# A change to a kernel

A Trainium2 kernel in raw Bass. Each change is traced through the code before it is run; then its result is given, and at the end why.

## The inputs

From the reference program:

~~~python
kernel_name = 'mk_xattn_seq_d4_seqx_r8_858b66'
~~~

The reference program's inputs, by name, type and shape:

~~~text
x: float32 [1, 1024, 128]
ctx_1024: float32 [1, 6404, 128]
mask_1x1xSxS_bk0: bool [1, 1, 1024, 1024]
L0_xattn_attn_norm_w: float32 [128]
L0_xattn_to_qkv_w: float32 [128, 3072]
L0_xattn_to_out_w: float32 [1024, 128]
L0_xattn_persist_mem: float32 [16, 16, 64]
L0_xattn_mem_pool_norm_w: float32 [128]
L0_xattn_to_mem_tokens_w: float32 [128, 128]
L0_xattn_ff_norm_w: float32 [128]
L0_xattn_ff_w1: float32 [128, 682]
L0_xattn_ff_b1: float32 [682]
L0_xattn_ff_w2: float32 [341, 128]
L0_xattn_ff_b2: float32 [128]
L1_xattn_Wq: float32 [128, 128]
L1_xattn_bq: float32 [128]
L1_xattn_Wk: float32 [128, 128]
L1_xattn_bk: float32 [128]
L1_xattn_Wv: float32 [128, 128]
L1_xattn_bv: float32 [128]
L1_xattn_Wo: float32 [128, 128]
L1_xattn_bo: float32 [128]
L1_xattn_W1: float32 [128, 512]
L1_xattn_b1: float32 [512]
L1_xattn_W2: float32 [512, 128]
L1_xattn_b2: float32 [128]
L2_xattn_Wq: float32 [128, 128]
L2_xattn_Wk: float32 [128, 128]
L2_xattn_Wv: float32 [128, 128]
L2_xattn_Wo: float32 [128, 128]
L2_xattn_bo: float32 [128]
L2_xattn_ln_gamma: float32 [128]
L2_xattn_ln_beta: float32 [128]
L3_xattn_sa_wq: float32 [128, 128]
L3_xattn_sa_bq: float32 [128]
L3_xattn_sa_wk: float32 [128, 128]
L3_xattn_sa_bk: float32 [128]
L3_xattn_sa_wv: float32 [128, 128]
L3_xattn_sa_bv: float32 [128]
L3_xattn_sa_wo: float32 [128, 128]
L3_xattn_sa_bo: float32 [128]
L3_xattn_ca_wq: float32 [128, 128]
L3_xattn_ca_bq: float32 [128]
L3_xattn_ca_wk: float32 [128, 128]
L3_xattn_ca_bk: float32 [128]
L3_xattn_ca_wv: float32 [128, 128]
L3_xattn_ca_bv: float32 [128]
L3_xattn_ca_wo: float32 [128, 128]
L3_xattn_ca_bo: float32 [128]
L3_xattn_ff_w1: float32 [128, 512]
L3_xattn_ff_b1: float32 [512]
L3_xattn_ff_w2: float32 [512, 128]
L3_xattn_ff_b2: float32 [128]
L3_xattn_ln1_g: float32 [128]
L3_xattn_ln1_b: float32 [128]
L3_xattn_ln2_g: float32 [128]
L3_xattn_ln2_b: float32 [128]
L3_xattn_ln3_g: float32 [128]
L3_xattn_ln3_b: float32 [128]
~~~

## The kernel

This version passes the check below. Parts that the changes do not touch are left out, as marked.

~~~python
from contextlib import ExitStack
import numpy as np
import concourse.bass as bass
from concourse import mybir
F32 = mybir.dt.float32
BF16 = mybir.dt.bfloat16
U8 = mybir.dt.uint8
ACT = mybir.ActivationFunctionType
ALU = mybir.AluOpType
AX = mybir.AxisListType
P = 128
N = 1024
C = 128
H = 16
HD = C // H
M = 6404
TPI = 4
# ... lines 18 to 26 left out
RUN_ROW = [1 + HD * sum(K_RUNS[:p]) for p in range(NPART)]
NR = 1 + NTERM * HD
VC = 3 * HD + 1
QT = N // P
HALF = 512
# ... lines 32 to 37 left out
PAIR_OF_ONES = float(np.uint32(0x3F803F80).view(np.float32))
SCALE = 1.0 / np.sqrt(np.float32(HD))
DH = 64
SEG = 64
NEX = 32
WK = NEX + P
# ... lines 44 to 57 left out
class Core:
    def __init__(self, nc, ctx):
        self.nc = nc
        self.ctx = ctx
# ... lines 62 to 64 left out
        self.step_done = ctx.enter_context(nc.semaphore("step_done"))
        self.products = 0
        self.phase_sems = []
        self.arrived = {}
        self.steps = 0
    def name(self, text):
        self.count += 1
        return f"{text}_{self.count}"
def scope_tools(k, ctx):
    nc = k.nc
    def sb(text, shape, dt=F32):
        return ctx.enter_context(nc.sbuf_tensor(k.name(text), shape, dt))
    def ps(text, shape):
        return ctx.enter_context(nc.psum_tensor(k.name(text), shape, F32))
    def sem(text):
        k.phase_sems.append(ctx.enter_context(nc.semaphore(k.name(text))))
        return k.phase_sems[-1]
    return sb, ps, sem
def open_phase(k, ctx):
    used, k.phase_sems = k.phase_sems, []
    def clear():
        with k.nc.Block() as block:
            @block.gpsimd
# ... lines 88 to 94 stand in the diff
    with ExitStack() as ctx:
        sb, ps, sem = scope_tools(k, ctx)
        banks = [ps("product", [P, HALF]) for _ in range(4)]
        product_ready, bank_free = k.product_ready, k.bank_free
        base = k.products
        k.products += len(pieces)
        block = ctx.enter_context(nc.Block())
        @block.tensor
        def _(pe):
            for n, (rows, cols, pairs) in enumerate(pieces):
                if n >= 4:
                    pe.wait_ge(bank_free, base + n - 3)
                for i, (w, a) in enumerate(pairs):
                    mm = pe.matmul(banks[n % 4][0:rows, 0:cols], w, a, start=(i == 0), stop=(i == len(pairs) - 1))
                mm.then_inc(product_ready, 1)
        def take(eng):
            for n, (rows, cols, _) in enumerate(pieces):
                eng.wait_ge(product_ready, base + n + 1)
                evacuate(eng, n, banks[n % 4][0:rows, 0:cols]).then_inc(bank_free, 1)
        if beside_vector is not None:
            @block.vector
            def _(dve):
                beside_vector(dve)
        if beside is not None:
            @block.gpsimd
            def _(pool):
                beside(pool)
        if on == "vector":
            @block.vector
            def _(dve):
                take(dve)
        else:
            @block.scalar
            def _(act):
                take(act)
def steps(k, on, fns):
    nc = k.nc
    with ExitStack() as ctx:
        _, _, sem = scope_tools(k, ctx)
        step_done = k.step_done
        base = k.steps
        k.steps += len(fns)
        block = ctx.enter_context(nc.Block())
        def chain(eng):
            for n, f in enumerate(fns):
                if n:
                    eng.wait_ge(step_done, base + n)
                f(eng).then_inc(step_done, 1)
        if on == "vector":
            @block.vector
            def _(dve):
                chain(dve)
        else:
            @block.scalar
            def _(act):
                chain(act)
def halves(out_rows, w, a):
    return [(out_rows, HALF, [(w, a[:, c * HALF:(c + 1) * HALF])]) for c in range(2)]
def cols(a, n, w=HALF):
    return a[:, n * w:(n + 1) * w]
def rms_norm(k, x, w, out, squares, root, n=N):
    nc = k.nc
    width = min(n, HALF)
    parts = range(n // width)
    with ExitStack() as ctx:
        _, ps, sem = scope_tools(k, ctx)
        bank = [ps("mean", [P, HALF]) for _ in parts]
# ... lines 162 to 167 left out
        def _(pe):
            for c in parts:
                pe.wait_ge(squared, c + 1)
                pe.matmul(bank[c][:, 0:width], k.mean_w[:], cols(squares, c, width), start=True, stop=True)\
                  .then_inc(mean_ready, 1)
        @block.scalar
        def _(act):
            for c in parts:
                act.activation(cols(squares, c, width), cols(x, c, width), ACT.Square).then_inc(squared, 1)
            for c in parts:
                act.wait_ge(mean_ready, c + 1)
                act.activation(cols(root, c, width), bank[c][:, 0:width], ACT.Sqrt, bias=k.eps[:, 0:1])\
                   .then_inc(root_ready, 1)
        @block.vector
        def _(dve):
            for c in parts:
                dve.wait_ge(root_ready, c + 1)
                dve.reciprocal(cols(root, c, width), cols(root, c, width)).then_inc(inverted, 1)
                dve.wait_ge(inverted, c + 1)
                dve.scalar_tensor_tensor(out=cols(out, c, width), in0=cols(x, c, width), scalar=w,
                                         in1=cols(root, c, width), op0=ALU.mult, op1=ALU.mult)
def layer_norm(k, x, g, b, out, centred, root):
    nc = k.nc
    with ExitStack() as ctx:
        sb, ps, sem = scope_tools(k, ctx)
        bank = [ps("mean", [P, HALF]) for _ in range(2)]
        spread = [ps("variance", [P, HALF]) for _ in range(2)]
        squares = sb("squares", [P, N])
# ... lines 196 to 204 left out
        def _(pe):
            for c in range(2):
                pe.matmul(bank[c][:], k.mean_w[:], cols(x, c), start=True, stop=True).then_inc(mean_ready, 1)
            for c in range(2):
                pe.wait_ge(squared, c + 1)
                pe.matmul(spread[c][:], k.mean_w[:], cols(squares, c), start=True, stop=True)\
                  .then_inc(variance_ready, 1)
        @block.scalar
        def _(act):
            for c in range(2):
                act.wait_ge(centred_ready, c + 1)
                act.activation(cols(squares, c), cols(centred, c), ACT.Square).then_inc(squared, 1)
            for c in range(2):
                act.wait_ge(variance_ready, c + 1)
                act.activation(cols(root, c), spread[c][:], ACT.Sqrt, bias=k.eps[:, 1:2]).then_inc(root_ready, 1)
            for c in range(2):
                act.wait_ge(scaled, c + 1)
                act.activation(cols(out, c), cols(centred, c), ACT.Identity, bias=b, scale=g)
        @block.vector
        def _(dve):
            for c in range(2):
                dve.wait_ge(mean_ready, c + 1)
                dve.tensor_tensor(cols(centred, c), cols(x, c), bank[c][:], ALU.subtract).then_inc(centred_ready, 1)
            for c in range(2):
                dve.wait_ge(root_ready, c + 1)
                dve.reciprocal(cols(root, c), cols(root, c)).then_inc(inverted, 1)
                dve.wait_ge(inverted, c + 1)
                dve.wait_ge(squared, c + 1)
                dve.tensor_tensor(cols(centred, c), cols(centred, c), cols(root, c), ALU.mult).then_inc(scaled, 1)
def load_everything(k, d):
    nc = k.nc
    sb, _, _ = scope_tools(k, k.ctx)
    k.x = sb("x", [P, N])
# ... lines 238 to 241 left out
    k.ident = sb("ident", [P, P])
# ... lines 243 to 245 left out
    k.queries = sb("queries", [P, H * N], BF16)
    k.v = {n: k.vecs[:, i:i + 1] for i, n in enumerate(VECS)}
    k.w = {n: k.squares[:, i, :] for i, n in enumerate(SQUARES)}
    with ExitStack() as ctx:
# ... lines 250 to 254 left out
        def _(sp):
            for i, (dst, src) in enumerate([(k.x[:], d["x_t"]), (k.vecs[:], d["vecs"]), (k.ident[:], d["ident"]),
# ... lines 257 to 261 left out
        def _(dve):
# ... lines 263 to 265 left out
            dve.wait_ge(loaded[2], 16)
            dve.tensor_copy(k.ident_b[:], k.ident[:]).then_inc(constant, 1)
            dve.wait_ge(constant, 1)
def start_loads(k, named):
    with ExitStack() as ctx:
        for name, _, _ in named:
            k.arrived[name] = k.ctx.enter_context(k.nc.semaphore(k.name("arrived_" + name)))
        block = ctx.enter_context(k.nc.Block())
        @block.sync
        def _(sp):
            for name, dst, src in named:
                sp.dma_start(dst, src).then_inc(k.arrived[name], 16)
def await_loads(k, *names):
    with ExitStack() as ctx:
        block = ctx.enter_context(k.nc.Block())
        @block.sync
        def _(sp):
            for name in names:
                sp.wait_ge(k.arrived[name], 16)
def windowed_layer(k, d):
    sb, _, _ = scope_tools(k, k.ctx)
    ff0 = {"w_o": sb("w_o", [P, H * DH // P, C]), "w1": sb("w1", [P, 2 * DFF]), "w2": sb("w2", [P, 3, C]),
           "b1": sb("b1", [P, 6])}
    qp = k.queries[:].bitcast(F32).rearrange("p (h n) -> p h n", n=N)
# ... lines 290 to 298 stand in the diff
    gated_ffn(k, ff0, qp)
def windowed_projections(k, d, ff0, mask, qp, kp, v_tok, v_ext):
    nc = k.nc
    with ExitStack() as lctx:
        sb, _, _ = scope_tools(k, lctx)
        w_qkv = sb("w_qkv", [P, 3 * H * DH])
        w_swap = sb("w_swap", [P, 2 * H * DH])
        cos = sb("cos", [P, N])
        sin = sb("sin", [P, N])
        xn = sb("x_normed", [P, N])
# ... lines 309 to 321 stand in the diff
        await_loads(k, "w_qkv", "w_swap", "cos", "sin")
        project_rotary(k, w_qkv, w_swap, xn, cos, sin, qp, kp)
        await_loads(k, "context", "squares", "mask", "persist_k", "persist_v")
        linear(k, [(P, HALF, [(xn[:, P * t:P * (t + 1)],
                               w_qkv[:, 2 * H * DH + HALF * c:2 * H * DH + HALF * (c + 1)])])
                   for t in range(QT) for c in range(2)],
               lambda e, n, b: e.activation(v_tok[:, n // 2, HALF * (n % 2):HALF * (n % 2 + 1)], b, ACT.Copy),
# ... lines 329 to 341 stand in the diff
    with ExitStack() as ctx:
        sb, ps, sem = scope_tools(k, ctx)
        plain = [ps("plain", [P, HALF]) for _ in range(2)]
        swapped = [ps("swapped", [P, HALF]) for _ in range(2)]
        by_cos = sb("by_cos", [P, 2, HALF])
        by_sin = sb("by_sin", [P, 2, HALF])
        projected = sem("projected")
        turned = sem("turned")
        summed = sem("summed")
        block = open_phase(k, ctx)
        @block.tensor
        def _(pe):
            for n, (kind, p, c) in enumerate(jobs):
                if n >= 2:
                    pe.wait_ge(turned, 2 * (n - 1))
                o = kind * H * DH + P * p
                pe.matmul(plain[n % 2][:], w_qkv[:, o:o + P], cols(xn, c), start=True, stop=True)
                pe.matmul(swapped[n % 2][:], w_swap[:, o:o + P], cols(xn, c), start=True, stop=True)\
                    .then_inc(projected, 1)
        @block.vector
        def _(dve):
            for n, (kind, p, c) in enumerate(jobs):
                dve.wait_ge(projected, n + 1)
                if n >= 2:
                    dve.wait_ge(summed, n - 1)
                dve.tensor_tensor(by_cos[:, n % 2, :], plain[n % 2][:], cols(cos, c), ALU.mult).then_inc(turned, 1)
                dve.tensor_tensor(by_sin[:, n % 2, :], swapped[n % 2][:], cols(sin, c), ALU.mult).then_inc(turned, 1)
        @block.gpsimd
# ... lines 370 to 377 stand in the diff
        sb, ps, sem = scope_tools(k, ctx)
        score = ps("score", [P, QT, 256])
        pt_tok = ps("pt_tokens", [P, HALF])
        pt_ext = ps("pt_extra", [P, HALF])
# ... lines 382 to 393 stand in the diff
        exp_ready = sem("exp_ready")
        inv_ready = sem("inv_ready")
        probs_ready = sem("probs_ready")
        turned = sem("turned")
        turned_copied = sem("turned_copied")
        o_ready = sem("o_ready")
        o_copied = sem("o_copied")
        block = open_phase(k, ctx)
        @block.tensor
        def _(pe):
            def scores(h):
                r = slice(DH * (h % 2), DH * (h % 2 + 1))
                if h >= 1:
# ... lines 407 to 415 stand in the diff
                pe.wait_ge(probs_ready, h + 1)
# ... lines 417 to 425 stand in the diff
                pe.wait_ge(turned_copied, 2 * (n + 1))
                if h >= 2 and h % 2 == 0 and c == 0:
                    pe.wait_ge(o_copied, h // 2)
                for t in range(4):
# ... lines 430 to 437 stand in the diff
                    turn(s - 2, 0)
                if s < H:
                    scores(s)
                if s >= 2:
                    values(s - 2, 0)
                    turn(s - 2, 1)
                    values(s - 2, 1)
        @block.vector
        def _(dve):
            m3 = mask[:].unsqueeze(1).to_broadcast([P, QT, WK])
            def mask_and_maximum(h):
                dve.wait_ge(scores_ready, h + 1)
                if h >= 2:
                    dve.wait_ge(exp_ready, QT * (h - 1))
                dve.scalar_tensor_tensor(out=sm[:, h % 2, :, :], in0=score[:, :, 0:WK], scalar=float(DH) ** -0.5,
                                         in1=m3, op0=ALU.mult, op1=ALU.add).then_inc(masked_ready, 1)
                dve.wait_ge(masked_ready, h + 1)
                dve.tensor_reduce(nmax[:, h % 2, :], sm[:, h % 2, :, :], AX.X, ALU.max, negate=True)\
                   .then_inc(max_ready, 1)
            def normalise(h):
                dve.wait_ge(exp_ready, QT * (h + 1))
                dve.reciprocal(inv[:, h % 2, :], tot[:, h % 2, :]).then_inc(inv_ready, 1)
# ... lines 460 to 466 stand in the diff
                dve.tensor_copy(qp[:, p, 0:HALF], o_bank[0][:])
                dve.tensor_copy(qp[:, p, HALF:N], o_bank[1][:]).then_inc(o_copied, 1)
            for s in range(H + 3):
                if s >= 4 and s % 2 == 0:
                    pair_out((s - 4) // 2)
                if s < H:
                    mask_and_maximum(s)
                if 1 <= s <= H:
                    normalise(s - 1)
        @block.scalar
        def _(act):
            def exps(h):
                act.wait_ge(max_ready, h + 1)
                if h >= 1:
                    act.wait_ge(probs_ready, h)
                for t in range(QT):
                    act.activation(pr[:, t, :], sm[:, h % 2, t, :], ACT.Exp, bias=nmax[:, h % 2, t:t + 1],
                                   accum_out=tot[:, h % 2, t:t + 1]).then_inc(exp_ready, 1)
            def copies(h, c):
                n = 2 * h + c
                act.wait_ge(turned, n + 1)
# ... lines 488 to 494 stand in the diff
                if s <= H:
                    exps(s - 1)
                if s >= 2:
                    copies(s - 2, 1)
def gated_ffn(k, ff0, o_pairs):
    nc = k.nc
    with ExitStack() as lctx:
        sb, _, _ = scope_tools(k, lctx)
        w_o, w1, w2, b1 = (ff0[n] for n in ("w_o", "w1", "w2", "b1"))
        t1, t2, xn = sb("t1", [P, N]), sb("t2", [P, N]), sb("x_normed", [P, N])
        gate = sb("gate", [P, 3, N])
        gated = sb("gated", [P, 3, N])
        await_loads(k, "w_o", "w1", "w2", "b1")
        linear(k, [(P, HALF, [(w_o[:, p, :], o_pairs[:, p, HALF * c:HALF * (c + 1)]) for p in range(H // 2)])
                   for c in range(2)],
               lambda e, n, b: e.tensor_tensor(cols(k.x, n), b, cols(k.x, n), ALU.add),
               beside=lambda pool: pool.memset(k.key_ring[:].bitcast(F32), 0.0))
        rms_norm(k, k.x[:], k.v["L0_xattn_ff_norm_w"], xn[:], t1[:], t2[:])
        jobs = [(g, c) for g in range(3) for c in range(2)]
        linear(k, [(FFT[g][1], HALF, [(w1[:, DFF + FFT[g][0]:DFF + FFT[g][0] + FFT[g][1]], cols(xn, c))])
                   for g, c in jobs],
               lambda e, n, b: e.activation(gate[0:b.shape[0], jobs[n][0], HALF * jobs[n][1]:HALF * (jobs[n][1] + 1)],
                                            b, ACT.Silu, bias=b1[0:b.shape[0], 3 + jobs[n][0]:4 + jobs[n][0]]),
               on="scalar", beside=lambda pool: pool.memset(k.queries[:].bitcast(F32), 0.0))
        linear(k, [(FFT[g][1], HALF, [(w1[:, FFT[g][0]:FFT[g][0] + FFT[g][1]], cols(xn, c))]) for g, c in jobs],
               lambda e, n, b: e.scalar_tensor_tensor(
# ... lines 521 to 523 left out
                   op0=ALU.add, op1=ALU.mult),
               beside=lambda pool: pool.memset(k.key_ring[0:1, :].bitcast(F32), PAIR_OF_ONES))
        linear(k, [(P, HALF, [(w2[0:FFT[g][1], g, :], gated[0:FFT[g][1], g, HALF * c:HALF * (c + 1)]) for g in range(3)])
                   for c in range(2)],
               lambda e, n, b: e.scalar_tensor_tensor(out=cols(k.x, n), in0=b, scalar=k.v["L0_xattn_ff_b2"],
                                                      in1=cols(k.x, n), op0=ALU.add, op1=ALU.add))
def query_terms(k, src, w, bias, qb, q_parts, zero_row):
    nc = k.nc
    with ExitStack() as ctx:
        sb, ps, sem = scope_tools(k, ctx)
        bank = [ps("q_product", [P, HALF]) for _ in range(2)]
        qf = sb("q", [P, N])
        rest = sb("q_rest", [P, N])
        part = [sb("q_part", [P, N], BF16) for _ in range(NPART)]
# ... lines 538 to 547 left out
        def _(pe):
            for c in range(2):
                pe.matmul(bank[c][:], w, cols(src, c), start=True, stop=True).then_inc(projected, 1)
        @block.scalar
        def _(act):
            for c in range(2):
                act.wait_ge(scaled, c + 1)
                act.activation(cols(part[0], c), cols(qf, c), ACT.Copy).then_inc(high, 1)
            for c in range(2):
                act.wait_ge(rest_ready, c + 1)
                act.activation(cols(part[1], c), cols(rest, c), ACT.Copy).then_inc(middle, 1)
        @block.vector
        def _(dve):
            for c in range(2):
                dve.wait_ge(projected, c + 1)
                if bias is None:
                    dve.tensor_scalar(cols(qf, c), bank[c][:], float(SCALE), None, ALU.mult).then_inc(scaled, 1)
                else:
                    dve.tensor_scalar(cols(qf, c), bank[c][:], bias, float(SCALE), ALU.add, ALU.mult)\
                       .then_inc(scaled, 1)
            for c in range(2):
                dve.wait_ge(high, c + 1)
                dve.tensor_tensor(cols(rest, c), cols(qf, c), cols(part[0], c), ALU.subtract).then_inc(rest_ready, 1)
            for c in range(2):
                dve.wait_ge(middle, c + 1)
                dve.tensor_tensor(cols(part[2], c), cols(rest, c), cols(part[1], c), ALU.subtract).then_inc(low, 1)
# ... lines 574 to 586 left out
def key_value_terms(k, src, tk, ni, wk, bk, wv, bv_row, k_parts, vb, pad):
    nc = k.nc
    cw = TPI * tk
    with ExitStack() as ctx:
        sb, ps, sem = scope_tools(k, ctx)
# ... lines 592 to 635 left out
        def _(pe):
            for c in range(ni):
# ... lines 638 to 642 left out
                for t in range(TPI):
                    o = cw * c + tk * t
                    mm = pe.matmul(vps[c % 2][0:tk, C * t:C * (t + 1)], src[:, o:o + tk], wv, start=True, stop=True)
                mm.then_inc(v_product, 1)
        @block.scalar
        def _(act):
            def middle_values(c):
                act.wait_ge(v_rest, c + 1)
                act.activation(v_slot(c, HD + 1), split4(vr[0:tk, c % 2, :]), ACT.Copy).then_inc(v_mid, 1)
            for c in range(ni):
# ... lines 653 to 656 left out
                if bk is None:
                    act.activation(kf[:, b, 0:cw], kps[b][:, 0:cw], ACT.Copy).then_inc(k_out, 1)
# ... lines 659 to 663 left out
                act.activation(kpart[:, 0, b, 0:cw], kf[:, b, 0:cw], ACT.Copy).then_inc(k_high, 1)
                act.wait_ge(v_out, c + 1)
                act.activation(v_slot(c, 0), split4(vf[0:tk, b, :]), ACT.Copy).then_inc(v_high, 1)
# ... lines 667 to 670 left out
        def _(dve):
# ... lines 672 to 677 left out
            for c in range(ni):
# ... lines 679 to 683 left out
                dve.tensor_tensor(vf[0:tk, b, :], vps[b][0:tk, :], vbias[0:tk].rearrange("p t n -> p (t n)"), ALU.add)\
# ... lines 685 to 711 left out
    if pad:
        last = vb[0:tk, :, TPI * ni - 1, :]
        steps(k, "vector", [lambda e: e.tensor_scalar(last, last, k.last_rows[0:tk, :], None, ALU.mult)])
def wide_attention(k, tk, ni, kb, qb, vb, k_parts, o_raw, o_whole=None, mask=None):
    nc = k.nc
    split_tiles = QT if o_whole is None else QT - WHOLE
    dve_cols = HALF - (QT - split_tiles) * P
    cw = TPI * tk
    nk = cw * ni
    with ExitStack() as ctx:
        sb, ps, sem = scope_tools(k, ctx)
# ... lines 723 to 726 left out
        pr = sb("probs", [P, 2 * TPI, HALF])
        pr_low = sb("probs_low", [P, 2 * TPI, HALF], BF16)
        mx = sb("chunk_max", [P, 2 * ni * QT])
        nmax = sb("neg_max", [P, QT], BF16)
# ... lines 731 to 751 left out
        pr_words = pr[:].bitcast(BF16).rearrange("p s (n two) -> p s n two", two=2)
# ... lines 753 to 773 left out
        def _(sp):
            def load(h, at):
                for p, run_length in enumerate(K_RUNS):
                    rows = RUN_ROW[p]
                    sp.dma_start(kb[rows:rows + HD * run_length, bass.ds(at, nk)],
# ... lines 779 to 802 left out
        def _(pe):
            def max_chunk(h, i, n0, units):
                kof = pe.snap((h % KRING) * MP + i * cw)
                qof = pe.snap(h * N)
                for u in units:
# ... lines 808 to 810 left out
                    for v in range(2):
                        t = 2 * u + v
                        out = mx_bank[u % 2][:, v, 0:cw]
                        mm = pe.matmul(out, qb[:, bass.ds(qof + t * P, P)], kb[:, bass.ds(kof, cw)],
                                       start=True, stop=mask is None)
                        if mask is not None:
                            mm = pe.matmul(out, k.ident_b[:], mask[0][:, bass.ds(i * cw + t * nk, cw)],
                                           start=False, stop=True)
                    mm.then_inc(max_scores, 1)
            def values(tile, slot, placed, first_tile=False, last_tile=False):
# ... lines 821 to 824 left out
                if o_whole is not None:
                    pe.wait_ge(v_placed, placed)
                    pe.matmul(small[32:32 + WV, 0:WHOLE * P], v_now[0:tk, slot, :],
                              pr[0:tk, 2 * slot + 1, dve_cols:HALF], start=first_tile, stop=last_tile)
                for t in range(split_tiles):
# ... lines 830 to 832 left out
                    pe.matmul(out, high(half, a, a + P), v, start=(first_tile and t == 0), stop=False,
                              skip_group_check=True)
                    mm = pe.matmul(out, pr_low[0:tk, half, a:a + P], v, start=False, stop=last_tile,
                                   skip_group_check=True)
                mm.then_inc(tile_used, 1)
            def turn_max(h, part):
# ... lines 839 to 841 left out
                for t in range(4):
                    mm = pe.matmul(small[0:1, P * t:P * (t + 1)], nmax[:, 4 * part + t:4 * part + t + 1], k.ident_b[:],
                                   start=True, stop=True)
                mm.then_inc(max_turned, 1)
            def body(h, i, first, last, ahead):
                g = pe.snap(h * ni + i) if not (isinstance(h, int) and isinstance(i, int)) else h * ni + i
                kof = pe.snap((h % KRING) * MP + i * cw)
                qof = pe.snap(h * N)
                if first:
                    pe.wait_ge(max_in_q, 2 * h + 2)
                for j in range(TPI):
                    for c in range(2):
# ... lines 854 to 856 left out
                        mm = pe.matmul(sc_bank[c][0:tk, :], kb[:, bass.ds(kof + j * tk, tk)],
                                       qb[:, bass.ds(qof + c * HALF, HALF)], start=True, stop=mask is None)
                        if mask is not None:
                            mm = pe.matmul(sc_bank[c][0:tk, :], k.ident_b[:],
                                           mask[1][:, bass.ds((i * TPI + j) * N + c * HALF, HALF)],
                                           start=False, stop=True)
                        mm.then_inc(scores_ready, 1)
# ... lines 864 to 888 left out
        def _(act):
            def max_into_queries(h, part):
                act.wait_ge(max_turned, 2 * h + part + 1)
                act.activation(qb[0:1, bass.ds(h * N + part * HALF, HALF)], small[0:1, :], ACT.Copy)\
                   .then_inc(max_in_q, 1)
            def place_values(h, i, g, pair, first):
# ... lines 895 to 900 left out
                act.activation(v_now[0:tk, 2 * pair:2 * pair + 2, :].rearrange("p t c -> p (t c)"),
                               v_whole[0:tk].rearrange("p s t c -> p (s t c)")[:, bass.ds(at, 2 * WV)], ACT.Copy)\
                   .then_inc(v_placed, 1)
            def body(h, i, first, last, ahead):
                g = h * ni + i
                g = g if isinstance(g, int) else act.snap(g)
                for j in range(TPI):
# ... lines 908 to 910 left out
                    for c in range(2):
# ... lines 912 to 914 left out
                        act.activation(pr[0:tk, 2 * j + c, :], sc_bank[c][0:tk, :], ACT.Exp).then_inc(exp_ready, 1)
# ... lines 916 to 921 left out
        def _(pool):
            def whole_values(h):
# ... lines 924 to 932 left out
                pool.tensor_tensor(w, v[:, :, HD + 1:2 * HD + 1], v[:, :, 2 * HD + 1:VC], ALU.add).then_inc(v_middle, 1)
                pool.wait_ge(v_middle, h + 1)
                pool.tensor_tensor(w, w, v[:, :, 0:HD], ALU.add).then_inc(v_ready, 1)
            if o_whole is not None:
                pool.memset(v_whole[0:tk, :, 0:TPI * ni - 1, HD:WV], 1.0)
                pool.tensor_copy(v_whole[0:tk, :, TPI * ni - 1, HD:WV],
                                 k.last_rows[0:tk].unsqueeze(1).to_broadcast([tk, 2, 1])).then_inc(v_ready, 1)
                whole_values(0)
            def body(h, i, first, last, ahead):
# ... lines 942 to 946 left out
                for j in range(TPI):
                    pool.wait_ge(exp_ready, 2 * TPI * g + 2 * j + 1)
                    pool.tensor_tensor(pr_low[0:tk, 2 * j, 0:mine], pr[0:tk, 2 * j, 0:mine], high(2 * j, 0, mine),
# ... lines 950 to 952 left out
        def _(dve):
            def take_max(n, slot, i, u):
                dve.wait_ge(max_scores, n + 1)
                dve.tensor_reduce(mx[:, bass.ds(slot * (ni * QT) + i * QT + 2 * u, 2)], mx_bank[u % 2][:, :, 0:cw],
                                  AX.X, ALU.max).then_inc(max_taken, 1)
            def head_maximum(h, taken):
# ... lines 959 to 962 left out
                dve.tensor_reduce(nmax[:], mx[:, bass.ds(slot * (ni * QT), ni * QT)].rearrange("p (i t) -> p t i", t=QT),
                                  AX.X, ALU.max, negate=True).then_inc(head_max, 1)
            def take_acc(h):
                dve.wait_ge(tile_used, (h + 1) * (TPI * ni))
                copy = dve.tensor_copy(o_raw[:, bass.ds(h * (QT * VC), split_tiles * VC)], acc[:, 0:split_tiles * VC])
# ... lines 968 to 972 left out
            def low_part(tiles_before, slot, of_last_head=False):
                dve.wait_ge(exp_ready, 2 * tiles_before + 2)
                if of_last_head:
                    half, a = 2 * slot, HALF // 2
                    dve.tensor_tensor(pr_low[0:tk, half, a:HALF], pr[0:tk, half, a:HALF], high(half, a, HALF),
                                      ALU.subtract)
                half = 2 * slot + 1
                dve.tensor_tensor(pr_low[0:tk, half, 0:dve_cols], pr[0:tk, half, 0:dve_cols], high(half, 0, dve_cols),
# ... lines 981 to 1002 left out
def normalised_output(k, o_raw, out_t, o_whole=None, any_key=None):
    nc = k.nc
    split_tiles = QT if o_whole is None else QT - WHOLE
    with ExitStack() as lctx:
        sb, _, _ = scope_tools(k, lctx)
        o = sb("o", [P, H, split_tiles, HD])
        oq = sb("o_query_major", [P, split_tiles, C])
        inv = sb("inverse", [P, H, split_tiles])
        v = o_raw[:].rearrange("p (h t c) -> p h t c", h=H, t=QT)[:, :, 0:split_tiles, :]
# ... lines 1012 to 1016 left out
        if any_key is not None:
            seen = any_key[:].unsqueeze(1).to_broadcast([P, H, QT])
            fns.append(lambda e: e.tensor_tensor(total, total, seen, ALU.mult))
        fns.append(lambda e: e.reciprocal(inv[:], total))
        if any_key is not None:
            fns.append(lambda e: e.tensor_tensor(inv[:], inv[:], seen, ALU.mult))
        fns += [
            lambda e: e.tensor_tensor(o[:], v[:, :, :, HD + 1:2 * HD + 1], v[:, :, :, 2 * HD + 1:VC], ALU.add),
            lambda e: e.tensor_tensor(o[:], o[:], v[:, :, :, 0:HD], ALU.add),
            lambda e: e.tensor_tensor(oq[:].rearrange("p t (h d) -> p h t d", h=H), o[:],
                                      inv[:].unsqueeze(3).to_broadcast([P, H, split_tiles, HD]), ALU.mult)]
        steps(k, "vector", fns)
        with ExitStack() as ctx:
            _, ps, sem = scope_tools(k, ctx)
            bank = [ps("turned", [P, HALF]) for _ in range(2)]
            turned = sem("turned")
# ... lines 1033 to 1036 left out
            if o_whole is not None:
                @block.sync
                def _(sp):
                    sp.dma_start(totals[:], o_whole[:, HD:WV, :].to_broadcast([H, HD, WHOLE * P]))\
# ... lines 1041 to 1043 left out
                def _(dve):
# ... lines 1045 to 1047 left out
                    dve.tensor_tensor(out_t[:, split_tiles * P:N], sums[:], totals[:], ALU.mult)
            @block.tensor
            def _(pe):
                for t in range(split_tiles):
                    pe.transpose(bank[t // 4][:, P * (t % 4):P * (t % 4 + 1)], oq[:, t, :], k.ident[:])\
                      .then_inc(turned, 1)
            @block.scalar
            def _(act):
                for c in range(2):
                    tiles = min(4, split_tiles - 4 * c)
                    act.wait_ge(turned, 4 * c + tiles)
                    act.activation(out_t[:, HALF * c:HALF * c + P * tiles], bank[c][:, 0:P * tiles], ACT.Copy)\
                       .then_inc(copied, 1)
def ffn(k, x_in, w1_d, b1_d, w2_d, b2, gelu):
    nc = k.nc
    with ExitStack() as lctx:
        sb, _, _ = scope_tools(k, lctx)
# ... lines 1065 to 1067 left out
        hid = sb("hidden", [P, FF // P, N])
# ... lines 1069 to 1081 left out
        linear(k, [(P, HALF, [(w1[:, P * g:P * (g + 1)], cols(x_in, c))]) for g, c in jobs],
               lambda e, n, b: e.activation(hid[:, jobs[n][0], HALF * jobs[n][1]:HALF * (jobs[n][1] + 1)], b, fn,
                                            bias=b1[:, jobs[n][0]:jobs[n][0] + 1]), on="scalar")
        linear(k, [(P, HALF, [(w2[:, g, :], hid[:, g, HALF * c:HALF * (c + 1)]) for g in range(FF // P)])
                   for c in range(2)],
               lambda e, n, b: e.scalar_tensor_tensor(out=cols(k.x, n), in0=b, scalar=b2, in1=cols(k.x, n),
                                                      op0=ALU.add, op1=ALU.add))
def project_residual(k, o_t, w, b):
    linear(k, halves(P, w, o_t), lambda e, n, bank: e.scalar_tensor_tensor(
        out=cols(k.x, n), in0=bank, scalar=b, in1=cols(k.x, n), op0=ALU.add, op1=ALU.add))
def program(nc, d, out):
    with ExitStack() as ctx:
        k = Core(nc, ctx)
        q_parts = nc.dram_tensor("q_parts", [H, NPART, HD, N], BF16).ap()
        k_parts = nc.dram_tensor("k_parts", [H, NPART, HD, MP], BF16).ap()
        k_self = nc.dram_tensor("k_self", [H, NPART, HD, N], BF16).ap()
        zero_row = nc.dram_tensor("zero_row", [1, H * N], BF16).ap()
# ... lines 1099 to 1101 left out
        sb, _, _ = scope_tools(k, ctx)
        kb = k.key_ring
        qb = k.queries
        o_raw = sb("o_raw", [P, H * QT * VC])
        hn = sb("normed", [P, N])
# ... lines 1107 to 1129 left out
        with ExitStack() as c2:
            s2 = scope_tools(k, c2)[0]
            t1, t2 = s2("t1", [P, N]), s2("t2", [P, N])
            layer_norm(k, k.x[:], v["L2_xattn_ln_gamma"], v["L2_xattn_ln_beta"], k.x[:], t1[:], t2[:])
            layer_norm(k, k.x[:], v["L3_xattn_ln1_g"], v["L3_xattn_ln1_b"], hn[:], t1[:], t2[:])
        with ExitStack() as c2:
            s2 = scope_tools(k, c2)[0]
            m_qk = s2("mask_query_key", [P, QT * N], BF16)
            m_kq = s2("mask_key_query", [P, QT * N], BF16)
            any_key = s2("any_key", [P, QT])
            with ExitStack() as c3:
                sbm, _, sem = scope_tools(k, c3)
                raw = sbm("mask_bytes", [P, 2, QT, N], U8)
                loaded = [sem("loaded") for _ in range(2)]
                turned = sem("turned")
# ... lines 1145 to 1150 left out
                def _(dve):
                    for i, m in enumerate((m_qk, m_kq)):
                        dve.wait_ge(loaded[i], 16)
                        dve.tensor_scalar(m[:].rearrange("p (t n) -> p t n", t=QT), raw[:, i], -1.0, BIG,
                                          ALU.add, ALU.mult).then_inc(turned, 1)
                    dve.tensor_reduce(any_key[:], raw[:, 0], AX.X, ALU.max).then_inc(turned, 1)
            vb = s2("values", [P, H, QT, VC], BF16)
# ... lines 1158 to 1160 left out
            wide_attention(k, P, 2, kb, qb, vb, k_self, o_raw, mask=(m_qk, m_kq))
            normalised_output(k, o_raw, o_t, any_key=any_key)
        project_residual(k, o_t, k.w["L3_xattn_sa_wo"], v["L3_xattn_sa_bo"])
        with ExitStack() as c2:
            s2 = scope_tools(k, c2)[0]
            t1, t2 = s2("t1", [P, N]), s2("t2", [P, N])
            layer_norm(k, k.x[:], v["L3_xattn_ln2_g"], v["L3_xattn_ln2_b"], hn[:], t1[:], t2[:])
        attend("L3_xattn_", hn, ("ca_wq", "ca_wk", "ca_wv"), v["L3_xattn_ca_bq"], v["L3_xattn_ca_bk"], d["bv_ca"])
        project_residual(k, o_t, k.w["L3_xattn_ca_wo"], v["L3_xattn_ca_bo"])
        with ExitStack() as c2:
            s2 = scope_tools(k, c2)[0]
            t1, t2 = s2("t1", [P, N]), s2("t2", [P, N])
            layer_norm(k, k.x[:], v["L3_xattn_ln3_g"], v["L3_xattn_ln3_b"], hn[:], t1[:], t2[:])
        ffn(k, hn, d["ff_w1_3"], d["ff_b1_3"], d["ff_w2_3"], v["L3_xattn_ff_b2"], gelu=False)
        with ExitStack() as c3:
            _, _, sem = scope_tools(k, c3)
            written = sem("written")
            block = open_phase(k, c3)
            @block.sync
            def _(sp):
                sp.dma_start(out, k.x[:]).then_inc(written, 16)
                sp.wait_ge(written, 16)
def host_layout(inp):
    c = np.ascontiguousarray
    ctx = inp["ctx_1024"][0]
    qkv = inp["L0_xattn_to_qkv_w"]
    swap = np.arange(2 * H * DH) ^ 1
    inv = (1.0 / 10000.0 ** (np.arange(0, DH, 2, dtype=np.float32) / np.float32(DH))).astype(np.float32)
    ang = np.repeat(np.arange(N, dtype=np.float32)[:, None] * inv[None, :], 2, axis=1)
    sign = np.where(np.arange(DH) % 2 == 0, -1.0, 1.0).astype(np.float32)
# ... lines 1191 to 1196 stand in the diff
    b1_tiles = np.zeros((P, 6), np.float32)
    for s in range(2):
        for g, (o, w) in enumerate(FFT):
            b1_tiles[0:w, 3 * s + g] = b1[s * DFF + o:s * DFF + o + w]
    w2 = np.zeros((3 * P, C), np.float32)
    w2[0:DFF] = inp["L0_xattn_ff_w2"]
    turned = ("L2_xattn_Wq", "L2_xattn_Wk", "L2_xattn_Wv", "L2_xattn_Wo")
    return {
        "x_t": c(inp["x"][0].T), "ctx_t": c(np.concatenate([ctx, ctx[0:MP - M]]).T),
        "vecs": c(np.stack([inp[n] for n in VECS], axis=1)),
        "squares": c(np.stack([inp[n].T if n in turned else inp[n] for n in SQUARES])),
        "ident": np.eye(P, dtype=np.float32),
        "last_rows": (np.arange(P) < LAST_VALID).astype(np.float32)[:, None],
        "w_qkv": c(qkv), "w_swap": c(qkv[:, 0:2 * H * DH][:, swap]),
        "cos": c(np.tile(np.cos(ang).T, (2, 1)).astype(np.float32)),
# ... lines 1212 to 1218 stand in the diff
        "ff_w1_1": c(inp["L1_xattn_W1"]), "ff_b1_1": c(inp["L1_xattn_b1"].reshape(FF // P, P).T),
        "ff_w2_1": c(inp["L1_xattn_W2"]),
        "ff_w1_3": c(inp["L3_xattn_ff_w1"]), "ff_b1_3": c(inp["L3_xattn_ff_b1"].reshape(FF // P, P).T),
        "ff_w2_3": c(inp["L3_xattn_ff_w2"]),
        "mask_qk": c(mask), "mask_kq": c(mask.T),
    }
def kernel(**inputs):
    import concourse.bacc as bacc
    from concourse.bass_utils import run_bass_kernel_spmd
    nc = bacc.Bacc("TRN2", target_bir_lowering=False, num_devices=1)
    arrays = host_layout({n: np.asarray(a) for n, a in inputs.items()})
    d = {n: nc.dram_tensor(f"in_{n}", a.shape, mybir.dt.from_np(a.dtype), kind="ExternalInput").ap()
         for n, a in arrays.items()}
    out = nc.dram_tensor("out_t", (C, N), F32, kind="ExternalOutput").ap()
    program(nc, d, out)
    r = run_bass_kernel_spmd(nc, [{f"in_{n}": a for n, a in arrays.items()}], core_ids=[0])
    return np.ascontiguousarray(r.results[0]["out_t"].T)[None]
~~~

## The check

Each version is built for the chip and then run in the instruction-level simulator with its race detector on. The run must end, and the outputs must be finite and agree with the reference within bounds. A version can fail by a data race, a semaphore race, a deadlock, NaN or inf, wrong values, a read of memory that it has not written, or a refusal by the build. The simulator fills memory that was never written with NaN and refuses most reads of bytes that still belong to an earlier tile.

## Change 1, to the kernel above

~~~diff
--- before.py
+++ after.py
@@ -88,7 +88,7 @@
             def _(pool):
                 for s in used:
                     pool.sem_clear(s)
-    ctx.callback(clear)
+    ctx.push(lambda t, e, tb: (print("ORIG", repr(e)[:600], __import__("traceback").format_tb(tb)[-2:]) if e else clear()) and False)
     return ctx.enter_context(k.nc.Block())
 def linear(k, pieces, evacuate, on="vector", beside=None, beside_vector=None):
     nc = k.nc
@@ -290,9 +290,9 @@
     with ExitStack() as lctx:
         sb, _, _ = scope_tools(k, lctx)
         mask = sb("window_mask", [P, WK])
-        kp = sb("k_pairs", [P, H // 2, NEX + N])
+        kp = sb("k_pairs", [P, H // 2, QT, WK])
         v_tok = sb("v_tokens", [P, QT, H * DH])
-        v_ext = sb("v_extra", [NEX, H * DH])
+        v_ext = sb("v_extra", [P, H * DH])
         windowed_projections(k, d, ff0, mask, qp, kp, v_tok, v_ext)
         windowed_attention(k, qp, kp, v_tok, v_ext, mask)
     k.key_ring = scope_tools(k, k.ctx)[0]("key_ring", [P, KRING * MP], BF16)
@@ -309,13 +309,14 @@
         t1 = sb("t1", [P, N])
         t2 = sb("t2", [P, N])
         pool = sb("pooled", [P, 4])
-        mem_tok = sb("mem_token", [P, 16])
+        mem_tok = sb("mem_token", [P, P // NEX, NEX])
+        persist_k = sb("persist_k", [P, H // 2, 16])
         start_loads(k, [
             ("w_qkv", w_qkv[:], d["w_qkv"]), ("w_swap", w_swap[:], d["w_swap"]), ("cos", cos[:], d["cos"]),
             ("sin", sin[:], d["sin"]), ("context", k.ctx_t[:], d["ctx_t"]),
             ("squares", k.squares[:], d["squares"].rearrange("w p n -> p w n")),
-            ("mask", mask[:], d["window_mask"]), ("persist_k", kp[:, :, 16:NEX], d["persist_k"]),
-            ("persist_v", v_ext[16:NEX, :], d["persist_v"]),
+            ("mask", mask[:], d["window_mask"]), ("persist_k", persist_k[:], d["persist_k"]),
+            ("persist_v", v_ext[:], d["persist_v"]),
             ("w_o", ff0["w_o"][:], d["w_out0"].rearrange("(p r) n -> r p n", r=P)), ("w1", ff0["w1"][:], d["ff_w1_0"]),
             ("w2", ff0["w2"][:], d["ff_w2_0"].rearrange("(g r) n -> r g n", r=P)), ("b1", ff0["b1"][:], d["ff_b1_0"])])
         rms_norm(k, k.x[:], k.v["L0_xattn_attn_norm_w"], xn[:], t1[:], t2[:])
@@ -329,13 +330,17 @@
                on="scalar", beside_vector=lambda dve: dve.reduce_sum(pool[:, 0:1], k.ctx_t[:, 0:M], AX.X))
         steps(k, "vector", [lambda e: e.tensor_scalar(pool[:, 1:2], pool[:, 0:1], 1.0 / M, None, ALU.mult)])
         rms_norm(k, pool[:, 1:2], k.v["L0_xattn_mem_pool_norm_w"], pool[:, 0:1], pool[:, 2:3], pool[:, 3:4], n=1)
+        steps(k, "vector", [lambda e: e.memset(mem_tok[:], 0.0)])
         linear(k, [(P, 1, [(k.w["L0_xattn_to_mem_tokens_w"], pool[:, 0:1])])],
-               lambda e, n, b: e.tensor_copy(mem_tok[:], b.to_broadcast([P, 16])))
-        linear(k, [(P, 16, [(w_qkv[:, H * DH + P * p:H * DH + P * (p + 1)], mem_tok[:])]) for p in range(H // 2)],
-               lambda e, n, b: e.tensor_copy(kp[:, n, 0:16], b))
-        linear(k, [(16, HALF, [(mem_tok[:], w_qkv[:, 2 * H * DH + HALF * c:2 * H * DH + HALF * (c + 1)])])
-                   for c in range(2)],
-               lambda e, n, b: e.tensor_copy(v_ext[0:16, HALF * n:HALF * (n + 1)], b))
+               lambda e, n, b: e.tensor_copy(mem_tok[:, :, 0:16], b.unsqueeze(2).to_broadcast([P, P // NEX, 16])))
+        linear(k, [(P, 16, [(w_qkv[:, H * DH + P * p:H * DH + P * (p + 1)], mem_tok[:, 0, 0:16])])
+                   for p in range(H // 2)],
+               lambda e, n, b: e.tensor_copy(kp[:, n, :, 0:16], b.unsqueeze(1).to_broadcast([P, QT, 16])),
+               beside=lambda g: g.tensor_copy(kp[:, :, :, 16:NEX],
+                                              persist_k[:].unsqueeze(2).to_broadcast([P, H // 2, QT, 16])))
+        linear(k, [(P, HALF, [(mem_tok[:].rearrange("p a b -> p (a b)"),
+                               w_qkv[:, 2 * H * DH + HALF * c:2 * H * DH + HALF * (c + 1)])]) for c in range(2)],
+               lambda e, n, b: e.tensor_tensor(cols(v_ext, n), b, cols(v_ext, n), ALU.add))
 def project_rotary(k, w_qkv, w_swap, xn, cos, sin, qp, kp):
     nc = k.nc
     jobs = [(kind, p, c) for p in range(H // 2) for kind in range(2) for c in range(2)]
@@ -370,8 +375,12 @@
         def _(pool):
             for n, (kind, p, c) in enumerate(jobs):
                 pool.wait_ge(turned, 2 * (n + 1))
-                out = qp[:, p, HALF * c:HALF * (c + 1)] if kind == 0 else kp[:, p, NEX + HALF * c:NEX + HALF * (c + 1)]
-                pool.tensor_tensor(out, by_cos[:, n % 2, :], by_sin[:, n % 2, :], ALU.add).then_inc(summed, 1)
+                if kind == 0:
+                    out, parts = cols(qp[:, p, :], c), (by_cos[:, n % 2, :], by_sin[:, n % 2, :])
+                else:
+                    out = kp[:, p, 4 * c:4 * (c + 1), NEX:WK]
+                    parts = [x[:, n % 2, :].rearrange("p (t n) -> p t n", n=P) for x in (by_cos, by_sin)]
+                pool.tensor_tensor(out, parts[0], parts[1], ALU.add).then_inc(summed, 1)
 def windowed_attention(k, qp, kp, v_tok, v_ext, mask):
     nc = k.nc
     with ExitStack() as ctx:
@@ -382,12 +391,13 @@
         o_bank = [ps("o", [P, HALF]) for _ in range(2)]
         sm = sb("masked", [P, 2, QT, WK])
         pr = sb("probs", [P, QT, WK])
-        pn = sb("probs_normed", [P, 2, QT, WK])
+        pn = sb("probs_normed", [P, 2, QT, P])
+        pn_ext = sb("probs_normed_extra", [P, 2, QT, NEX])
         nmax = sb("neg_max", [P, 2, QT])
         tot = sb("total", [P, 2, QT])
         inv = sb("inverse", [P, 2, QT])
         ptt = sb("pt_tokens_s", [P, 2, HALF])
-        pte = sb("pt_extra_s", [NEX, 2, HALF])
+        pte = sb("pt_extra_s", [P, 2, P])
         scores_ready = sem("scores_ready")
         masked_ready = sem("masked_ready")
         max_ready = sem("max_ready")
@@ -407,9 +417,7 @@
                     pe.wait_ge(masked_ready, h)
                 for t in range(QT):
                     q = qp[r, h // 2, P * t:P * (t + 1)]
-                    pe.matmul(score[:, t, 0:NEX], q, kp[r, h // 2, 0:NEX], start=True, stop=True)
-                    mm = pe.matmul(score[:, t, NEX:WK], q, kp[r, h // 2, NEX + P * t:NEX + P * (t + 1)],
-                                   start=True, stop=True)
+                    mm = pe.matmul(score[:, t, 0:WK], q, kp[r, h // 2, t, :], start=True, stop=True)
                 mm.then_inc(scores_ready, 1)
             def turn(h, c):
                 n = 2 * h + c
@@ -417,9 +425,9 @@
                 if n >= 1:
                     pe.wait_ge(turned_copied, 2 * n)
                 for t in range(4):
-                    pe.transpose(pt_tok[:, P * t:P * (t + 1)], pn[:, h % 2, 4 * c + t, NEX:WK], k.ident[:])
-                    mm = pe.transpose(pt_ext[0:NEX, P * t:P * (t + 1)], pn[:, h % 2, 4 * c + t, 0:NEX], k.ident[:])
-                mm.then_inc(turned, 1)
+                    pe.transpose(pt_tok[:, P * t:P * (t + 1)], pn[:, h % 2, 4 * c + t, :], k.ident[:])
+                pe.transpose(pt_ext[:, 0:P], pn_ext[:, h % 2, 4 * c:4 * c + 4, :].rearrange("p t n -> p (t n)"),
+                             k.ident[:]).then_inc(turned, 1)
             def values(h, c):
                 rows = slice(DH * (h % 2), DH * (h % 2 + 1))
                 n = 2 * h + c
@@ -430,8 +438,8 @@
                     out = o_bank[c][rows, P * t:P * (t + 1)]
                     pe.matmul(out, v_tok[:, 4 * c + t, DH * h:DH * (h + 1)], ptt[:, n % 2, P * t:P * (t + 1)],
                               start=True, stop=False)
-                    mm = pe.matmul(out, v_ext[:, DH * h:DH * (h + 1)], pte[:, n % 2, P * t:P * (t + 1)],
-                                   start=False, stop=True)
+                    r = slice(NEX * t, NEX * (t + 1))
+                    mm = pe.matmul(out, v_ext[r, DH * h:DH * (h + 1)], pte[r, n % 2, :], start=False, stop=True)
                 mm.then_inc(o_ready, 1)
             for s in range(H + 2):
                 if s >= 2:
@@ -460,7 +468,9 @@
                 dve.wait_ge(inv_ready, h + 1)
                 if h >= 2:
                     dve.wait_ge(turned, 2 * (h - 1))
-                dve.tensor_tensor(pn[:, h % 2, :, :], pr[:], inv[:, h % 2, :].unsqueeze(2).to_broadcast([P, QT, WK]),
+                weight = inv[:, h % 2, :].unsqueeze(2)
+                dve.tensor_tensor(pn[:, h % 2, :, :], pr[:, :, NEX:WK], weight.to_broadcast([P, QT, P]), ALU.mult)
+                dve.tensor_tensor(pn_ext[:, h % 2, :, :], pr[:, :, 0:NEX], weight.to_broadcast([P, QT, NEX]),
                                   ALU.mult).then_inc(probs_ready, 1)
             def pair_out(p):
                 dve.wait_ge(o_ready, 4 * (p + 1))
@@ -488,7 +498,7 @@
                 if n >= 2:
                     act.wait_ge(o_ready, n - 1)
                 act.activation(ptt[:, n % 2, :], pt_tok[:], ACT.Copy).then_inc(turned_copied, 1)
-                act.activation(pte[:, n % 2, :], pt_ext[0:NEX, :], ACT.Copy).then_inc(turned_copied, 1)
+                act.activation(pte[:, n % 2, :], pt_ext[:, 0:P], ACT.Copy).then_inc(turned_copied, 1)
             for s in range(1, H + 2):
                 if s >= 2:
                     copies(s - 2, 0)
@@ -1191,6 +1201,8 @@
     qi, ki = np.arange(P)[:, None], np.arange(P)[None, :]
     window = np.where((qi >= ki) & (qi // SEG == ki // SEG), 0.0, -BIG).astype(np.float32)
     pm = inp["L0_xattn_persist_mem"]
+    persist_v = np.zeros((P // NEX, 2, 16, H * DH), np.float32)
+    persist_v[:, 1] = pm.transpose(1, 0, 2).reshape(16, H * DH)
     mask = inp["mask_1x1xSxS_bk0"][0, 0]
     pad_rows = lambda a, n: np.concatenate([a, np.zeros((n - a.shape[0],) + a.shape[1:], a.dtype)])
     b1 = inp["L0_xattn_ff_b1"]
@@ -1212,7 +1224,7 @@
         "sin": c(np.tile((np.sin(ang) * sign).T, (2, 1)).astype(np.float32)),
         "window_mask": c(np.concatenate([np.zeros((P, NEX), np.float32), window], axis=1)),
         "persist_k": c(pm.reshape(H // 2, 2, 16, DH).transpose(1, 3, 0, 2).reshape(P, H // 2, 16)),
-        "persist_v": c(pm.transpose(1, 0, 2).reshape(16, H * DH)),
+        "persist_v": persist_v.reshape(P, H * DH),
         "w_out0": c(inp["L0_xattn_to_out_w"]), "ff_w1_0": c(inp["L0_xattn_ff_w1"]), "ff_w2_0": w2,
         "ff_b1_0": b1_tiles,
         "bv1": c(inp["L1_xattn_bv"]), "bv_sa": c(inp["L3_xattn_sa_bv"]), "bv_ca": c(inp["L3_xattn_ca_bv"]),
~~~

### Trace

1. Hunks in order.
 - `open_phase`: `ctx.callback(clear)` becomes a pushed lambda.
 - `windowed_layer`: `kp` becomes [P,8,8,160], `v_ext` becomes [P,1024].
 - `windowed_projections`: `mem_tok` is [P,4,32], a new `persist_k` is [P,8,16], two DMA destinations change, a memset is added, and three `linear` calls are rewritten, one with a Pool copy beside it.
 - `project_rotary`: the Pool output view changes.
 - `windowed_attention`: `pn` is split into `pn` and `pn_ext`, `pte` is [P,2,128]; scores use one matmul per tile, `turn` one extra transpose, `values` 32-row slices, `normalise` two multiplies, `copies` a new extent.
 - Host: `persist_v` becomes [128,1024].

2. Does the clear still run, once and in place? The lambda evaluates `print(...) if e else clear()`. Without an exception that is `clear()`, which returns None, and `None and False` is falsy. It is pushed before `enter_context(k.nc.Block())`, so it unwinds after the phase's block, and the semaphores entered earlier are still alive. The order equals the old one.

3. Space. `kp` goes from 8·1056·4 = 33792 to 8·8·160·4 = 40960 bytes; `persist_k` adds 512, `mem_tok` 448. Growth is 8128 bytes. The peak is in `project_rotary`:
 - x 4096, queries 32768, w_o 4096, w1 at most 3072 (DFF ≤ 384), w2 1536, b1 24.
 - mask 640, kp 40960, v_tok 32768, v_ext 4096.
 - w_qkv 12288, w_swap 8192, cos, sin and xn 12288, t1 and t2 8192, pooled, mem_tok and persist_k 1040, by_cos and by_sin 8192.
 
 The printed sum is 174248. The context, squares, `ident_b` and constants are declared in omitted lines, and the printed `ident` is not in that sum. A context of 6404 to 6656 columns is up to 26624, about 17 squares 8704, the idents and mean weights about 1280, small ones a few hundred. That gives about 211100 against about 208 KiB (the Trainium skill's SBUF page gives 224 minus 16 KiB). The fit is tight and part of it rests on unseen lines, but no printed line exceeds the limit.
 Attention: sm 10240, pr 5120, pn 8192, pn_ext 2048, ptt 4096, pte 1024, after the projection scope is gone. Ample.

4. Are all bytes of `kp` written before the scores read 160 columns? Rotary for kind 1 writes `kp[:, p, 4 * c:4 * (c + 1), NEX:WK]`: p=0,c=0 gives tiles 0..3, c=1 tiles 4..7, up to p=7. The sources are [P,512] viewed as [P,4,128], the same count. Columns 0:16 come from `kp[:, n, :, 0:16]` for n=0..7, with b [P,16] broadcast to [P,8,16]. Columns 16:32 come from the Pool copy of `persist_k`. Its load is awaited in `await_loads(... "persist_k", "persist_v")`, earlier than this block. No byte remains unwritten.

5. Do Vector and Pool race in that block? Vector writes columns 0:16 of each 160-wide row, Pool 16:32: disjoint bytes. The Pool copy is SBUF to SBUF with one partition dimension and three free ones (8,8,16), within a 4-D pattern, and touches no PSUM. PE reads `mem_tok[:, 0, 0:16]` and weights, neither written there. The block's end precedes attention.

6. Mem tokens. The memset of all 128 columns sits in its own block through `steps`. Then `mem_tok[:, :, 0:16]` [P,4,16] takes b [P,1], unsqueezed to [P,1,1] and broadcast. Used as lhsT it gives output row 32a+b: the token value for b<16, zero for b≥16. `v_ext` holds zeros in rows 32a+0..15 and persistent rows in 32a+16..31, from `persist_v[:, 1]` = (16,1024) broadcast to (4,16,1024). The in-place add thus gives four copies of the old 32 rows. One input is PSUM, the other SBUF, legal on Vector. The load was awaited before.

7. Scores. `score[:, t, 0:WK]` has a pitch of 1024 bytes, so 640 bytes stay within a bank. Tile t uses `kp[r, h//2, t, :]`: 32 extras, then tokens 128t.., the same columns as before. Both operands start at partition 0 or 64. One start per tile, no group left open. `masked_ready` ≥ h still guards reuse.

8. `normalise`: the first multiply carries no increment. Can PE read `pn` too early? PE waits on `probs_ready`, incremented by the second, later multiply on Vector. The Trainium skill's Vector page says a held next operation does not start until the pipe empties, and the PSUM page that the engine's queue is strict FIFO; the Vector page's stale-read warning concerns a reader with no semaphore. Here completion of the second operation is signalled, after the first has finished. The passing `pair_out` relies on the same form, but the closure is the FIFO plus drain. Counts stay one per head, so `act.wait_ge(probs_ready, h)` covers both reads of `pr`. Reuse: h=2 waits `turned` ≥ 2, both turns of head 0; h=15 waits 28, heads 0..13. Both buffers are covered.

9. `turn`: n=0 writes four token transposes, then one of `pn_ext[:, 0, 0:4, :]`, contiguous 128 columns, into `pt_ext[:,0:128]`. Row 32t+e holds extra e of tile t. The increment is on the last one, and matmuls complete in program order. n=1 waits `turned_copied` ≥ 2, n=31 waits 62; `copies` still increments twice per n. `pte[:, n%2, :]` and `pt_ext[:, 0:P]` are both [128,128] fp32. Slot reuse: n=2 waits `o_ready` ≥ 1, values 0.

10. `values`: for t, lhsT `v_ext[32t:32t+32, 64h..]`, rhs `pte[32t:32t+32, n%2, :]`, K=32, M=64, N=128. Starts 0/32/64/96 match on both sides, legal row positions. Question: do different row tiles hit one bank at once, the collision in the PSUM page? Between tile t's and t+1's 32-row matmul stands the 128-row `v_tok` matmul, which needs every row group, so two disjoint row tiles are never adjacent on this bank. After t=3 (row 96), the next write of `o_bank[c]` again begins with a 128-row one. Accumulation: start=True at K=128, then start=False on the same elements; the bit is set, so it adds.

11. PSUM count: score 4, pt_tok 1, pt_ext 1, o 2, equal to 8. Local `r` in `values` shadows nothing used there; `rows` stays.

12. Weighing: no fault found in values, waits or shapes. The riskiest new access is the row-tiled `v_ext[r, ...]`/`pte[r, ...]` accumulation, closed by the intervening `pe.matmul(out, v_tok[...], ptt[...])`. The remaining risk is a build refusal, by space or by a partition-96 operand. The debugging print leaves results alone. The forecast is a pass.

Verdict before the run: it passes the check (chance of passing: 77 in 100).

### Result

The version failed with a data race.

~~~text
PsumBankConflict: PSUM bank conflict (core 0): PE WRITE(o_86) and the earlier PE WRITE(o_86) both use PSUM bank 6, partitions 0-31, and nothing orders them: the earlier instruction is PE instruction #125 and engine PE is only synchronized with PE instructions through #115. PSUM collision: two Tensor Engine matmuls from different row tiles (stationary operands at SBUF partitions 0 and 32, tiling mode 32x64) write the same PSUM bank quadrant (partitions 0-63 and 0-63) without ordering. The PE array runs different row tiles of one tiling mode concurrently; on trn2 this is NRT error 1004 (PSUM_COLLISION) at 4 or more fp32 columns per matmul and silently wrong sums at 1-2 columns.
Prior Instruction I-844 :  PE Matmult out=[dt.float32@o_86_set:[[512, 64], [1, 128]]] in=[dt.float32@pt_extra_s_96_set:[[256, 32], [1, 128]], dt.float32@v_extra_23_set:[[1024, 32], [1, 64]]] start_tensor_calc=False stop_tensor_calc=True tile_size=(32, 64) tile_position=(0, 0) 
Current Instruction I-846 :  PE Matmult out=[dt.float32@o_86_set+128:[[512, 64], [1, 128]]] in=[dt.float32@pt_extra_s_96_set+8192:[[256, 32], [1, 128]], dt.float32@v_extra_23_set+32768:[[1024, 32], [1, 64]]] start_tensor_calc=False stop_tensor_calc=True tile_size=(32, 64) tile_position=(32, 0) 
~~~

## Trying a fix

The message names two PE writes into `o_86`, bank 6: I-844, row position 0, and I-846, row position 32, both in mode 32x64 on partitions 0-63. In `values`, these are the `v_ext[r, ...]` matmuls of t=0 and t=1; I-846's output offset of 128 is tile 1's columns. The change's `r = slice(NEX * t, NEX * (t + 1))` moved the extras from one row tile to four, all writing one `o_bank[c]`. Step 10 asked about this collision but took the `v_tok` matmul between them as an ordering. It is only queue order; no semaphore is waited on there, and PE is synchronized only through #115, while I-844 is #125. A repair can make PE wait for the completion of the previous extra matmul. Doing so inside `values` keeps the packed transpose and its layout.

~~~diff
--- before.py
+++ after.py
@@ -407,4 +407,5 @@
         turned = sem("turned")
         turned_copied = sem("turned_copied")
+        extra_added = sem("extra_added")
         o_ready = sem("o_ready")
         o_copied = sem("o_copied")
@@ -436,4 +437,6 @@
                     pe.wait_ge(o_copied, h // 2)
                 for t in range(4):
+                    if t >= 1:
+                        pe.wait_ge(extra_added, 3 * n + t)
                     out = o_bank[c][rows, P * t:P * (t + 1)]
                     pe.matmul(out, v_tok[:, 4 * c + t, DH * h:DH * (h + 1)], ptt[:, n % 2, P * t:P * (t + 1)],
@@ -441,4 +444,6 @@
                     r = slice(NEX * t, NEX * (t + 1))
                     mm = pe.matmul(out, v_ext[r, DH * h:DH * (h + 1)], pte[r, n % 2, :], start=False, stop=True)
+                    if t < 3:
+                        mm.then_inc(extra_added, 1)
                 mm.then_inc(o_ready, 1)
             for s in range(H + 2):
~~~

Tiles 0 to 2 each add one to `extra_added`; tile t waits for 3n+t, so every row tile starts after the previous one has completed, up to 96 at n=31. Each wait counts only increments that stand before it in the PE queue, and each increment follows the preceding wait on PE, so no deadlock or semaphore race arises. Heads h and h+1 use different partition halves, and h+2 waits `o_copied`. One semaphore is added and cleared with the phase. The remaining risk is a later hidden fault. Chance of passing: 86 in 100.

The patched version passed the check.

The run confirms the waits in the simulator; the patched version was not run on a chip. The fault is cured with the packed transpose kept. The `v_tok` matmul of tile t also waits for extra t-1. Tile 0 does not wait on `extra_added`; its wait on `turned_copied` puts it after the preceding `turn`, which stands in the PE queue behind tile 3 of the call before. A wait is not the only repair: extras kept in one row tile, as before the change, do not meet this fault.

## Why change 1 failed

The PSUM page leaves different row tiles writing one bank to software to synchronize; disjoint columns do not help. Before the change, `v_ext` and `pte` had `NEX` rows starting at partition 0, so all extras used one row tile, for which queue order was enough.

By that page, writes from different row tiles of one tiling mode that meet in one bank and quadrant raise error 1004 at four or more fp32 columns per matmul; here there are 128. Whether a 128-row matmul between them prevents this on a chip is unclear.

The trace in hindsight. Step 10 asked the deciding question and closed it with the 128-row matmul "which needs every row group, so two disjoint row tiles are never adjacent". The check does not take that matmul as an ordering, and `values` had no wait inside its loop over t. The slice `r` and the single `out` bank showed it before the run. Step 12 ranked this access riskiest and closed it with the same assumption.

Step 8 also leans on a reason that the page does not bear out: the Vector page calls the DRAIN a start-to-start gap, not a data-visibility fence, so it does not prove that the first multiply's bytes are visible when the second one's increment arrives. The patched version keeps both multiplies with one increment and passed, so the check accepts that pair; the drain argument is not thereby proved.

To carry over. When a change slices matmul operands at partitions 32t, list which PSUM bank and quadrant each row tile writes. Two row tiles of one tiling mode need a bank or a quadrant each, or, on one bank and quadrant, a wait or an explicit drain between them; the check does not accept a full-height matmul in between as that ordering.
